# A change to a kernel

A Trainium2 kernel in raw Bass. Each change is traced through the code before it is run; then its result is given, and at the end why.

## The inputs

From the reference program:

~~~python
kernel_name = 'mk_gnn_ffn_d1_gnn_r32_bd2e38'
~~~

The reference program's inputs, by name, type and shape:

~~~text
x: float32 [3125, 256]
src: int32 [53125]
dst: int32 [53125]
L0_gnn_w: float32 [1]
L0_gnn_W1: float32 [64, 256]
L0_gnn_W2: float32 [32, 64]
L0_gnn_W3: float32 [256, 32]
L0_ffn_gamma: float32 [256]
L0_ffn_beta: float32 [256]
L0_ffn_Wr: float32 [256, 8]
L0_ffn_br: float32 [8]
L0_ffn_W1: float32 [8, 256, 512]
L0_ffn_b1: float32 [8, 512]
L0_ffn_W2: float32 [8, 512, 256]
L0_ffn_b2: float32 [8, 256]
~~~

## The kernel

This version passes the check below. Parts that the changes do not touch are left out, as marked.

~~~python
from contextlib import ExitStack
import concourse.bass as bass
from concourse import mybir
from concourse.alu_op_type import AluOpType as ALU
F32 = mybir.dt.float32
BF16 = mybir.dt.bfloat16
F16 = mybir.dt.float16
I32 = mybir.dt.int32
ACT = mybir.ActivationFunctionType
AX = mybir.AxisListType
P = 128
N = 3125
E = 53125
D = 256
T = 125
NT = N // T
G = 5
NG = NT // G
F1, F2 = 64, 32
EC = E // T
WD = 5
NQ = T // WD
NW = NT * NQ
CH = P
WC = WD * NT
WC2 = WC + 1
WB = 8
NBUF = 3
NC = -(-NQ // WB)
MAX_ROUNDS = -(-E // CH)
NX = 8
H = 512
KD, KH = D // P, H // P
NB = (2 * N + NX * (P - 1)) // P
MIN_QUADS = -(-(-(-2 * N // P)) // 4)
MAX_QUADS = NB // 4
EPS = 1e-5
MAGIC = 12582912.0
HALF_RANGE = 2048
NO_EDGE = -2.0e5
BIG = 3.0e38
def build(nc, x, src, dst, gnn_w, gW1, gW2, gW3, gamma, beta, Wr, br, W1, b1, W2, b2, out):
    ctx = ExitStack()
    with ctx:
        def sb(name, shape, dt, where=ctx):
            return where.enter_context(nc.sbuf_tensor(name, shape, dt))
        def sem(name):
            return ctx.enter_context(nc.semaphore(name))
        def ds(start, size):
            return bass.DynSlice(start, size)
        kl_dram = nc.dram_tensor("edge_key_lo", [E + CH, 2], F32, kind="Internal").ap()
        tok_dram = nc.dram_tensor("token_rows", [N, D], F32, kind="Internal").ap()
        pair_dram = nc.dram_tensor("pair_rows", [2 * N + NB * P, D], F32, kind="Internal").ap()
# ... lines 54 to 89 left out
        psum = ctx.enter_context(nc.psum_tensor("psum", [P, 8, 512], F32))
        acc = psum[:, 0:4, :].rearrange("p b c -> p (b c)")
        L = {n: sem("load_" + n) for n in ("dst", "src", "nextrow", "first", "small", "few", "experts")}
        x_in = [sem(f"load_x{g}") for g in range(NG)]
        c_pool, c_dve, c_pe = sem("const_pool"), sem("const_dve"), sem("const_pe")
        c_act, c_more, gW1_psum = sem("const_act"), sem("const_more"), sem("gW1_psum")
        link_dve, link_round, link_late = sem("link_dve"), sem("link_round"), sem("link_late")
        hi_got, kl_ready, kl_stored = sem("hi_got"), sem("kl_ready"), sem("kl_stored")
        crossing, rows_psum, rows_used = sem("crossing"), sem("rows_psum"), sem("rows_used")
        unsorted_dve, unsorted_pe = sem("unsorted_dve"), sem("unsorted_pe")
        start_dve, start_pe, size_dve, size_pe = sem("start_dve"), sem("start_pe"), sem("size_dve"), sem("size_pe")
        idx_ready, got_key = sem("idx_ready"), sem("got_key")
        rounds_ready = sem("rounds_ready")
        gW1_centred, var_ready, std_ready, rstd_ready, std_tried = sem("gW1_centred"), sem("var_ready"), sem("std_ready"), sem("rstd_ready"), sem("std_tried")
        xT_psum, xT_sb, z_psum, z_sb = sem("xT_psum"), sem("xT_sb"), sem("z_psum"), sem("z_sb")
        res_sum, zhi, zrest, zmid, zsplit = sem("res_sum"), sem("zhi"), sem("zrest"), sem("zmid"), sem("zsplit")
        keyT_psum, keyT_sb = sem("keyT_psum"), sem("keyT_sb")
        onehots, win_psum, win_sb = sem("onehots"), sem("win_psum"), sem("win_sb")
        at_in, applied, cts_pad = [[sem(f"at_in{i}_{k}") for k in range(2)] for i in range(NBUF)], sem("applied"), sem("cts_pad")
        y_ready, yT_psum, yT_sb = sem("y_ready"), sem("yT_psum"), sem("yT_sb")
        h2_psum, h2_sb, h3_psum = sem("h2_psum"), sem("h2_sb"), sem("h3_psum")
# ... lines 111 to 143 left out
        prep = ExitStack()
        edge_i = sb("edge_i", [T, 2, EC], I32, prep)
        next_i = sb("next_i", [T, 1], I32, prep)
        dst16 = sb("dst16", [T, EC + 1], F16, prep)
        ends = sb("ends", [T, 2], F32, prep)
        one16 = sb("one16", [T, 1], F16, prep)
# ... lines 150 to 152 left out
        next_f = sb("next_f", [T, 1], F32, prep)
        hi_f = sb("hi_f", [T, EC], F32, prep)
        kl_f = sb("kl_f", [T, EC, 2], F32, prep)
        inv = sb("inv", [T, 3], F32, prep)
        pad = sb("pad", [1, 2 * CH], F32, prep)
        cnt = sb("cnt", [T, 4, NG], F32, prep)
        junk = sb("junk", [T, EC], F32, prep)
        mean_w = sb("mean_w", [F1, 2], F32, prep)
        flag = sb("flag", [P, 2], F32, prep)
# ... lines 162 to 219 left out
        def chain(eng, s):
            st = {"base": 0, "n": 0}
            def done(ins):
                st["n"] += 1
                ins.then_inc(s, 1)
            def settle():
                eng.wait_ge(s, st["base"] + st["n"])
            def start(base):
                st["base"], st["n"] = base, 0
            return done, settle, start, st
        def spread(eng, to, from_, s):
            for p0, p1 in ((0, 112), (112, T)):
                eng.dma_start(to[p0:p1], from_[p0:p1]).then_inc(s, 16)
        def load_x(eng, g):
            spread(eng, res[:, g * G:(g + 1) * G, :], x_t[:, g * G:(g + 1) * G, :], x_in[g])
        PAIRS = ((0, 2), (2, 4), (4, 5))
        Z_BANK = (7, 0, 1, 2, 4)
        FILLED = [len(range(i, NT, NBUF)) for i in range(NBUF)]
        SHARES = ((0, 6), (6, 12), (12, 18), (18, NT))
        H3 = (6, 7, 0)
        TURN = (1, 2)
        ALL_BUT_LAST = NT - G
        halves = ((0, 3), (3, 5))
        SET = 5
        def at_count(r, i, par, half=1):
            return at_in[par][half], (r * FILLED[par] + i + 1) * 16
        PARTS = ((0, 12), (12, NT))
        def bank_of(c):
            return 4 + 2 * (c % 2)
        def fin(g):
            n = G * D
            flat = w1_sb[0:T].rearrange("p e k h -> p (e k h)")
            return flat[:, g * n:(g + 1) * n].rearrange("p (t d) -> p t d", t=G)
        edges_of = {n: v.rearrange("(p c) -> p c", c=EC) for n, v in (("dst", dst), ("src", src))}
        x_t = x.rearrange("(t p) d -> p t d", p=T)
        out_t = out.rearrange("(t p) d -> p t d", p=T)
# ... lines 256 to 258 left out
        def later_tiles(eng, body):
            with eng.Fori(0, (NT - 4) // NBUF) as i:
                for par in range(NBUF):
                    body(NBUF * i + NBUF + par, i + 1, par)
            body(NT - 1, (NT - 1) // NBUF, (NT - 1) % NBUF)
        def middle_quads(eng):
            return eng.value_load(quads_i[0:1, 0:1], min_val=MIN_QUADS - 3, max_val=MAX_QUADS - 3)
        def all_blocks(eng, middle, body):
            for b in range(8):
                body(b, b % 4, b // 4, False)
            with eng.Fori(2, middle + 2) as i:
                for j in range(4):
                    body(4 * i + j, j, i, False)
            for j in range(4):
                body(4 * (middle + 2) + j, j, middle + 2, True)
        def static(b):
            return isinstance(b, int)
        @block.sync
        def _(sp):
# ... lines 278 to 280 left out
            load_x(sp, 1)
            sp.dma_start(gW2_sb[:], gW2).then_inc(L["small"], 16)
            sp.dma_start(gW3_sb[:], gW3.rearrange("(a p) f -> p a f", p=P)).then_inc(L["small"], 16)
            sp.dma_start(b1_rows[:], b1.rearrange("e (c p) -> (e c) p", p=P)).then_inc(L["small"], 16)
            sp.wait_ge(kl_ready, 2)
            spread(sp, kl_dram[0:E, :].rearrange("(p c) k -> p (c k)", c=EC), kl_f[:].rearrange("p c k -> p (c k)"), kl_stored)
            sp.dma_start(kl_dram[E:E + CH, :].rearrange("(a c) k -> a (c k)", a=1), pad[:]).then_inc(kl_stored, 16)
            load_x(sp, 3)
            sp.dma_start(wr_sb[:], Wr.rearrange("(a p) e -> p a e", p=P)).then_inc(L["few"], 16)
            sp.dma_start(w_sb[:], gnn_w.rearrange("(a b) -> a b", a=1).broadcast_to([P, 1])).then_inc(L["few"], 16)
            for to, from_ in ((gamT, gamma), (betT, beta)):
                sp.dma_start(to[:], from_.rearrange("(k p) -> p k", p=P), allow_slow_non_contiguous=True).then_inc(L["few"], 16)
            sp.dma_start(br_sb[:], br.rearrange("(a d) -> a d", a=1).broadcast_to([T, NX])).then_inc(L["few"], 16)
            sp.wait_ge(cts_pad, 1)
            sp.wait_ge(rounds_ready, 1)
            n_rounds = sp.value_load(rounds_i[0:1, 0:1], min_val=1, max_val=MAX_ROUNDS)
            with sp.Fori(0, n_rounds) as r:
                def turn(kt, i, par, first=False):
                    sp.wait_ge(win_sb, r * NT * NC + (kt + 1) * NC)
                    sp.nop(nofuse=True)
                    sp.wait_ge(applied, SET + r * NT + (0 if first else kt - 2))
                    sp.nop(nofuse=True)
                    for half, (h0, h1) in enumerate(PARTS):
                        sp.dma_start_transpose(at[:, par, h0:h1, :], cts[:, par, h0:h1, :].rearrange(
                            "p h d -> p (h d)")).then_inc(at_in[par][half], 16)
                for kt in range(NBUF):
                    turn(kt, 0, kt, True)
                later_tiles(sp, turn)
            sp.wait_ge(y_ready, 1)
            sp.dma_start(w1_sb[:].rearrange("p e k h -> p (e k) h"),
                         W1.rearrange("e (k p) h -> p (e k) h", p=P)).then_inc(L["experts"], 16)
            sp.dma_start(w2_sb[:].rearrange("p e k h -> p (e k) h"),
                         W2.rearrange("e (k p) h -> p (e k) h", p=P)).then_inc(L["experts"], 16)
            sp.dma_start(b2_sb[:], b2.rearrange("(a e) h -> a e h", a=1).broadcast_to([P, NX, D])).then_inc(L["experts"], 16)
            for g in range(NG):
                sp.wait_ge(tok_norm, (g + 1) * G)
                spread(sp, tok_t[:, g * G:(g + 1) * G, :], tok[:, g * G:(g + 1) * G, :], tok_stored)
            sp.wait_ge(tok_stored, 32 * NG)
            sp.wait_ge(slots_ready, 1)
            lower = sp.value_load(low_quads[0:1, 0:1], min_val=1, max_val=MAX_QUADS)
            for i in range(4):
                sp.wait_ge(scattered[i], 16 * lower)
            for g in range(NG):
                spread(sp, tok[:, g * G:(g + 1) * G, :], pair_t[:, g * G:(g + 1) * G, 0, :], low_in[g])
            middle = middle_quads(sp)
            for i in range(4):
                sp.wait_ge(scattered[i], 16 * (middle + 3))
            for g in range(NG):
                spread(sp, fin(g), pair_t[:, g * G:(g + 1) * G, 1, :], fin_in[g])
        @block.gpsimd
        def _(pool):
            pool.iota(iota[:], pattern=[[1, P]], base=0, channel_multiplier=0,
                      allow_small_or_imprecise_dtypes=True).then_inc(c_pool, 1)
            pool.iota(part[:], pattern=[[0, 1]], base=0, channel_multiplier=1,
                      allow_small_or_imprecise_dtypes=True).then_inc(c_pool, 1)
            pool.iota(key_thr[:], pattern=[[NT * WD, NW]], base=-NT * HALF_RANGE, channel_multiplier=0,
                      allow_small_or_imprecise_dtypes=True).then_inc(c_pool, 1)
# ... lines 338 to 343 left out
            pool.memset(eps[:], EPS).then_inc(c_pool, 1)
            pool.memset(eps2[:], EPS * EPS).then_inc(c_pool, 1)
            pool.memset(pad[:], NO_EDGE).then_inc(c_pool, 1)
            pool.memset(start_f[:, NG:NG + 1], float(E)).then_inc(c_pool, 1)
            pool.memset(gW3T[:], 0.0).then_inc(c_more, 1)
            pool.memset(h2T[:].rearrange("p t n -> p (t n)"), 0.0).then_inc(c_more, 1)
            pool.memset(ones16[:], 1.0).then_inc(c_more, 1)
            pool.memset(zeros16[:], 0.0).then_inc(c_more, 1)
            pool.iota(tile1[:], pattern=[[1, NT]], base=1, channel_multiplier=0,
                      allow_small_or_imprecise_dtypes=True).then_inc(c_more, 1)
            pool.iota(ex_m8[:], pattern=[[0, NT], [1, NX]], base=-NX, channel_multiplier=0,
                      allow_small_or_imprecise_dtypes=True).then_inc(c_more, 1)
            pool.iota(count_up[:], pattern=[[1, P]], base=0, channel_multiplier=0,
                      allow_small_or_imprecise_dtypes=True).then_inc(c_more, 1)
            def gather_edges():
                for g in range(NG):
                    pool.indirect_dma_start(out=gath[:, g, :, :].rearrange("p c k -> p (c k)"), out_offset=None,
                                            in_=kl_dram,
                                            in_offset=bass.IndirectOffsetOnAxis(ap=start_i[:, g:g + 1], axis=0)
                                            ).then_inc(got_key, 16)
            pool.wait_ge(idx_ready, 1)
            pool.wait_ge(kl_stored, 48)
            gather_edges()
            pool.wait_ge(rounds_ready, 1)
            n_rounds = pool.value_load(rounds_i[0:1, 0:1], min_val=1, max_val=MAX_ROUNDS)
            with pool.Fori(0, n_rounds) as r:
                pool.wait_ge(idx_ready, r + 2)
                pool.wait_ge(keyT_psum, (r + 1) * 4)
                pool.wait_ge(applied, SET + r * NT + NT // 2)
                pool.nop(nofuse=True)
                gather_edges()
            def gather_column(b, j):
                pool.tensor_copy(gcol[:, j:j + 1], gidx[:, ds(b, 1)]).then_inc(gcol_ready, 1)
            def scatter_column(b, j, i):
                if not (static(b) and b < 4):
                    pool.wait_ge(scattered[j], 16 * i)
                pool.tensor_copy(scol[:, j:j + 1], sidx[:, ds(b, 1)]).then_inc(scol_ready, 1)
            def gather_block(b, j):
                pool.wait_ge(gcol_ready, b + 1)
                pool.nop(nofuse=True)
                pool.indirect_dma_start(out=xg[:, j, :], out_offset=None, in_=tok_dram,
                                        in_offset=bass.IndirectOffsetOnAxis(ap=gcol[:, j:j + 1], axis=0)
                                        ).then_inc(xg_in[j], 16)
            def scatter_block(b, j):
                pool.wait_ge(scol_ready, b + 1)
                pool.wait_ge(down_sb, b + 1)
                pool.nop(nofuse=True)
                pool.indirect_dma_start(out=pair_dram, out_offset=bass.IndirectOffsetOnAxis(ap=scol[:, j:j + 1], axis=0),
                                        in_=yb[:, j, :], in_offset=None).then_inc(scattered[j], 16)
            def block(b, j, i, last):
                scatters = not (static(b) and b < 2)
                if scatters:
                    scatter_column(b - 2, (j - 2) % 4, i if j >= 2 else i - 1)
                if not last:
                    pool.wait_ge(xgT_psum, b + 1)
                    gather_column(b + 4, j)
                    gather_block(b + 4, j)
                if scatters:
                    scatter_block(b - 2, (j - 2) % 4)
# ... lines 403 to 416 left out
        def _(act):
# ... lines 418 to 428 left out
            def copy_gW1T():
                act.wait_ge(gW1_psum, 1)
                act.copy(gW1T[:].rearrange("p k f -> p (k f)"), psum[:, 7, 0:2 * F1]).then_inc(c_act, 1)
            def copy_weights():
                act.wait_ge(c_pe, 1)
                act.copy(gW2T[:], psum[0:F1, 7, 2 * F1:2 * F1 + F2]).then_inc(c_act, 1)
                act.wait_ge(c_more, 2)
                act.copy(gW3T[0:F2, :], psum[0:F2, 7, 160:160 + D]).then_inc(c_act, 1)
                act.copy(b1T[:].rearrange("p e c -> p (e c)"), psum[:, 7, 416:416 + NX * KH]).then_inc(c_act, 1)
            def copy_xT(g):
                if g >= 2:
                    act.wait_ge(z_psum, g - 1)
                for i, (t0, t1) in enumerate(PAIRS):
                    n, k = (t1 - t0) * KD * T, g * len(PAIRS) + i
                    act.wait_ge(xT_psum, k + 1)
                    act.copy(xT[:, g % 2, i, 0:n], psum[:, 5 + k % 2, 0:n]).then_inc(xT_sb, 1)
            def deviation(g):
                act.wait_ge(var_ready, g + 1)
                act.activation(std[:, g * G:(g + 1) * G], mv[:, g * G:(g + 1) * G, 1], ACT.Sqrt,
                               bias=eps[0:T, :]).then_inc(std_ready, 1)
            def scale_z(g):
                grp = slice(g * G, (g + 1) * G)
                act.wait_ge(z_psum, g + 1)
                act.wait_ge(rstd_ready, g + 1)
                for i, t in enumerate(range(g * G, (g + 1) * G)):
                    act.activation(z[:, t, :], psum[0:T, Z_BANK[g], i * F1:(i + 1) * F1], ACT.Copy,
                                   scale=rstd[:, t:t + 1]).then_inc(z_sb, 1)
                act.wait_ge(z_sb, (g + 1) * G)
                act.copy(z3[:, grp, 0, :], z[:, grp, :]).then_inc(zhi, 1)
            def copy_mid(g):
                act.wait_ge(zrest, g + 1)
                act.copy(z3[:, g * G:(g + 1) * G, 1, :], zres[:, g * G:(g + 1) * G, :]).then_inc(zmid, 1)
# ... lines 461 to 472 left out
            act.wait_ge(rounds_ready, 1)
            n_rounds = act.value_load(rounds_i[0:1, 0:1], min_val=1, max_val=MAX_ROUNDS)
            with act.Fori(0, n_rounds) as r:
                for i, (w0, w1) in enumerate(((0, 4 * T), (4 * T, NW))):
                    act.wait_ge(keyT_psum, r * 4 + 2 + i + 1)
                    act.copy(keyT[:, 1, w0:w1, :], psum[:, 6 + i, 0:w1 - w0].unsqueeze(2).broadcast_to(
                        [P, w1 - w0, 2])).then_inc(keyT_sb, 1)
                def window(kt, par, c):
                    nw = min(WB, NQ - c * WB)
                    nb, wb = (2, WB // 2) if nw == WB else (1, nw)
                    bank = bank_of(c)
                    act.wait_ge(win_psum, 1 + r * NT * NC + kt * NC + c + 1)
                    d0 = c * WB * WD
                    act.copy(cts[:, par, :, d0:d0 + nw * WD].rearrange("p h (b d) -> p b h d", b=nb),
                             psum[:, bank:bank + nb, 0:wb * WC].rearrange("p b (d h) -> p b h d", h=NT)).then_inc(win_sb, 1)
                def tile(kt, i, par):
                    for half in range(2):
                        act.wait_ge(*at_count(r, i - 1, par, half))
                    for c in range(NC):
                        window(kt, par, c)
# ... lines 493 to 499 left out
            def relu_y(g):
                for h, (t0, t1) in enumerate(halves):
                    act.wait_ge(yT_psum, g * 2 + h + 1)
                    act.activation(y1T[:, t0:t1, :].rearrange("p t n -> p (t n)"), psum[0:F1, 4 + h, 0:(t1 - t0) * T],
                                   ACT.Relu).then_inc(yT_sb, 1)
            def relu_h2(g):
                for h, (t0, t1) in enumerate(halves):
                    act.wait_ge(h2_psum, g * 2 + h + 1)
                    act.activation(h2T[0:F2, t0:t1, :].rearrange("p t n -> p (t n)"), psum[0:F2, 4 + h, 0:(t1 - t0) * T],
                                   ACT.Relu).then_inc(h2_sb, 1)
            def deviation2(g):
                act.wait_ge(tok_var, g + 1)
                act.activation(std_2[:, g * G:(g + 1) * G], mv2[:, g * G:(g + 1) * G, 1], ACT.Sqrt,
                               bias=eps2[0:T, :], scale=1.0 + EPS).then_inc(tok_std, 1)
            def normalise2(g):
                act.wait_ge(tok_scale, g + 1)
                for t in range(g * G, (g + 1) * G):
                    act.activation(tok[:, t, :], res[:, t, :], ACT.Identity, bias=shift2[:, t:t + 1],
                                   scale=rstd2[:, t:t + 1]).then_inc(tok_norm, 1)
            def copy_tokT(g):
                for t in range(G):
                    act.wait_ge(tokT_psum, g * G + t + 1)
                    act.copy(tokT[:, :, t, :], psum[:, TURN[(g * G + t) % len(TURN)], 0:KD * T].rearrange(
                        "p (k n) -> p k n", k=KD)).then_inc(tokT_sb, 1)
# ... lines 524 to 545 left out
            def copy_w1(b, j):
                e = act.value_load(ebi[0:1, ds(b, 1)], min_val=0, max_val=NX - 1)
                if not (static(b) and b < 2):
                    act.wait_ge(up_psum, b - 1)
                act.copy(w1_now[:, j % 2, :, :].rearrange("p k h -> p (k h)"),
                         w1_sb[:, ds(e, 1), :, :].rearrange("p a k h -> p (a k h)")).then_inc(w1_copied, 1)
            copy_w1(0, 0)
            def block(b, j, i, last):
                if not (last and j == 3):
                    copy_w1(b + 1, j + 1)
                act.wait_ge(up_sb, b + 1)
                if not (static(b) and b < 2):
                    act.wait_ge(down_psum, b - 1)
                act.activation(hT[:, j % 2, :, :].rearrange("p k n -> p (k n)"),
                               up[:, j % 2, :, :].rearrange("p k n -> p (k n)"), ACT.Gelu).then_inc(gelu_sb, 1)
# ... lines 561 to 566 left out
        def _(pe):
            def keep_going(n, bank, c0):
                for _ in range(n):
                    pe.matmul(psum[:, bank, c0:c0 + 3 * P], later[:], later[:].unsqueeze(1).broadcast_to([P, 3, P]),
                              start=(bank != 3), stop=True, skip_group_check=(bank == 3))
            def turn_first_weights():
                pe.wait_ge(gW1_centred, 1)
                for k in range(KD):
                    last = pe.transpose(psum[:, 7, k * F1:(k + 1) * F1], gW1_sb[:, k * P:(k + 1) * P], ident[0:F1, 0:F1])
                last.then_inc(gW1_psum, 1)
            def turn_weights():
                pe.wait_ge(L["small"], 48)
                pe.wait_ge(z_sb, G)
                pe.transpose(psum[0:F1, 7, 2 * F1:2 * F1 + F2], gW2_sb[:], ident[0:F2, 0:F2])
                for k in range(KD):
                    pe.transpose(psum[0:F2, 7, 160 + k * P:160 + (k + 1) * P], gW3_sb[:, k, :], ident[:])
                last = pe.transpose(psum[:, 7, 416:416 + NX * KH], b1_rows[:], ident[0:NX * KH, 0:NX * KH])
                last.then_inc(c_pe, 1)
            def turn_x_rows(g):
                pe.wait_ge(x_in[g], 32)
                for i, (t0, t1) in enumerate(PAIRS):
                    n = g * len(PAIRS) + i
                    if n >= 2:
                        pe.wait_ge(xT_sb, n - 1)
                    for t in range(t0, t1):
                        for k in range(KD):
                            c = ((t - t0) * KD + k) * T
                            last = pe.transpose(psum[:, 5 + n % 2, c:c + T], res[:, g * G + t, k * P:(k + 1) * P], ident[0:T, 0:T])
                    last.then_inc(xT_psum, 1)
            def first_layer(g):
                for i, (t0, t1) in enumerate(PAIRS):
                    pe.wait_ge(xT_sb, g * len(PAIRS) + i + 1)
                    for t in range(t0, t1):
                        for k in range(KD):
                            c = ((t - t0) * KD + k) * T
                            last = pe.matmul(psum[0:T, Z_BANK[g], t * F1:(t + 1) * F1], xT[:, g % 2, i, c:c + T], gW1T[:, k, :],
                                             start=(k == 0), stop=(k == KD - 1))
                last.then_inc(z_psum, 1)
            def crossing_rows():
                pe.wait_ge(crossing, 2)
                for g in range(NG):
                    grp = slice(g * T, (g + 1) * T)
                    pe.matmul(psum[0:T, g, 0:EC + 1], crossed[:, grp], dst16[:], start=True, stop=True)
                    pe.matmul(psum[0:T, g, EC + 1:EC + 2], passed[:, grp], one16[:], start=True, stop=True).then_inc(rows_psum, 1)
            pe.wait_ge(c_dve, 2)
            keep_going(14, 7, 0)
            crossing_rows()
            turn_x_rows(0)
            turn_first_weights()
            pe.wait_ge(rows_used, 1)
            pe.wait_ge(unsorted_dve, 1)
            pe.matmul(psum[:, 3, 0:1], ones[0:T, :], inv[:, 2:3], start=True, stop=True).then_inc(unsorted_pe, 1)
            pe.wait_ge(c_act, 1)
            first_layer(0)
            turn_x_rows(1)
            first_layer(1)
            pe.wait_ge(start_dve, 1)
            pe.matmul(psum[0:NG, 3, P:P + T], start_f[:, 0:NG], ident[0:T, 0:T], start=True, stop=True)
            pe.matmul(psum[0:NG, 3, P + T:P + T + 1], start_f[0:1, 1:NG + 1], ident[0:1, 0:1],
                      start=True, stop=True).then_inc(start_pe, 1)
            turn_x_rows(2)
            first_layer(2)
            pe.wait_ge(size_dve, 1)
            pe.matmul(psum[0:1, 3, 0:NG], largest_size[:], ident[0:NG, 0:NG], start=True, stop=True).then_inc(size_pe, 1)
            turn_x_rows(3)
            first_layer(3)
            turn_x_rows(4)
            turn_weights()
            first_layer(4)
            pe.wait_ge(z_sb, NT)
            pe.wait_ge(rounds_ready, 1)
            pe.wait_ge(c_more, 7)
            for b in range(4):
                pe.matmul(psum[:, b, :], ones16[0:1, :], zeros16[:], start=True, stop=True).then_inc(applied, 1)
            for s_ in (applied, win_psum):
                pe.matmul(psum[:, 5, :], ones16[0:1, :], zeros16[:], start=True, stop=True).then_inc(s_, 1)
            pe.wait_ge(c_act, 4)
            n_rounds = pe.value_load(rounds_i[0:1, 0:1], min_val=1, max_val=MAX_ROUNDS)
            with pe.Fori(0, n_rounds) as r:
                pe.wait_ge(got_key, (r + 1) * 16 * NG)
                for a in range(2):
                    for g in range(NG):
                        last = pe.transpose(psum[:, 4 + 2 * a + g // 4, (g % 4) * T:(g % 4 + 1) * T], gath[:, g, :, a],
                                            ident[0:T, 0:T])
                        if g >= 3:
                            last.then_inc(keyT_psum, 1)
                keep_going(4, 3, F1)
                pe.wait_ge(keyT_sb, (r + 1) * 4)
                def window(kt, par, c, early):
                    if c < 2:
                        pe.wait_ge(onehots, (r * NT + kt) * 4 + 2 + 2 * c)
                    if not early:
                        pe.wait_ge(win_sb, r * NT * NC + kt * NC + c - 1)
                    for q in range(c * WB, min((c + 1) * WB, NQ)):
                        i = q - c * WB
                        last = pe.matmul(psum[:, bank_of(c) + i // 4, (i % 4) * WC:(i % 4 + 1) * WC],
                                         oh_lo[:, par, q, :], oh_col[:, par, q, 0:WC], start=True, stop=True)
                    last.then_inc(win_psum, 1)
                def apply(kt, i, par, c):
                    if c % 2 == 0:
                        pe.wait_ge(*at_count(r, i, par, c // 2))
                    for h in range(*SHARES[c]):
                        for k in range(3):
                            last = pe.matmul(acc[:, h * F1:(h + 1) * F1], at[0:T, par, h, :],
                                             z3[:, ds(kt, 1), k, :].rearrange("p a f -> p (a f)"),
                                             start=False, stop=True, skip_group_check=True)
                    if c == NC - 1:
                        last.then_inc(applied, 1)
                for kt in range(NBUF):
                    for c in range(NC):
                        window(kt, kt, c, kt == 0 and c < 2)
                        if kt < 2:
                            keep_going(1, 3, F1)
                        if kt == 2 and c == 0:
                            pe.wait_ge(zsplit, NG)
                        if kt >= 2:
                            apply(kt - 2, 0, kt - 2, c)
                def tile(kt, i, par):
                    for c in range(NC):
                        window(kt, par, c, False)
                        apply(kt - 2, i if par == 2 else i - 1, (par + 1) % NBUF, c)
# ... lines 688 to 692 left out
            def turn_y(g):
                pe.wait_ge(y_ready, g + 1)
                if g >= 1:
                    pe.wait_ge(h2_sb, 2 * g)
                for h, (t0, t1) in enumerate(halves):
                    for t in range(t0, t1):
                        last = pe.transpose(psum[0:F1, 4 + h, (t - t0) * T:(t - t0 + 1) * T], y1[:, g * G + t, :], ident[0:T, 0:T])
                    last.then_inc(yT_psum, 1)
            def second_layer(g):
                for h, (t0, t1) in enumerate(halves):
                    pe.wait_ge(yT_sb, g * 2 + h + 1)
                    pe.matmul(psum[0:F2, 4 + h, 0:(t1 - t0) * T], gW2T[:], y1T[:, t0:t1, :].rearrange("p t n -> p (t n)"),
                              start=True, stop=True).then_inc(h2_psum, 1)
            def third_layer(g):
                for i in range(len(H3)):
                    if g >= 1:
                        pe.wait_ge(h3_used, (g - 1) * len(H3) + i + 1)
                    for t in range(2 * i, min(2 * i + 2, G)):
                        pe.wait_ge(h2_sb, g * 2 + (1 if t < 3 else 2))
                        c = (t % 2) * D
                        last = pe.matmul(psum[0:T, H3[i], c:c + D], h2T[:, t, :], gW3T[:], start=True, stop=True)
                    last.then_inc(h3_psum, 1)
            def turn_tokens(g):
                for t in range(G):
                    i = g * G + t
                    pe.wait_ge(tok_norm, i + 1)
                    if i >= len(TURN):
                        pe.wait_ge(tokT_sb, i + 1 - len(TURN))
                    for k in range(KD):
                        last = pe.transpose(psum[:, TURN[i % len(TURN)], k * T:(k + 1) * T], tok[:, i, k * P:(k + 1) * P], ident[0:T, 0:T])
                    last.then_inc(tokT_psum, 1)
            def logits(g):
                if g == 0:
                    pe.wait_ge(bias_sb, 1)
                if g == NG - 1:
                    pe.wait_ge(logit_sb, 1)
                for t in range(G):
                    pe.wait_ge(tokT_sb, g * G + t + 1)
                    c = P + (g * G + t) * NX
                    for k in range(KD):
                        last = pe.matmul(psum[0:T, 3, c:c + NX], tokT[:, k, t, :], wr_gam[:, k, :], start=(k == 0), stop=(k == KD - 1))
                last.then_inc(logit_psum, 1)
# ... lines 735 to 767 left out
            def turn_x(b, j, i):
                pe.wait_ge(xg_in[j], 16 * (i + 1))
                if not (static(b) and b < 2):
                    pe.wait_ge(xgT_sb, b - 1)
                for k in range(KD):
                    last = pe.transpose(psum[:, 6 + j % 2, k * P:(k + 1) * P], xg[:, j, k * P:(k + 1) * P], ident[:])
                last.then_inc(xgT_psum, 1)
            def up_mm(b, j):
                pe.wait_ge(w1_copied, b + 1)
                pe.wait_ge(xgT_sb, b + 1)
                if not (static(b) and b < 2):
                    pe.wait_ge(up_sb, b - 1)
                for c in range(KH):
                    for k in range(KD):
                        last = pe.matmul(psum[:, j % 2, c * P:(c + 1) * P],
                                         w1_now[:, j % 2, k, c * P:(c + 1) * P],
                                         xgT[:, j % 2, k, :], start=(k == 0), stop=(k == KD - 1))
                last.then_inc(up_psum, 1)
            def down_mm(b, j):
                e = pe.value_load(ebi[0:1, ds(b, 1)], min_val=0, max_val=NX - 1)
                pe.wait_ge(gelu_sb, b + 1)
                if not (static(b) and b < 2):
                    pe.wait_ge(down_sb, b - 1)
                for k in range(KH):
                    last = pe.matmul(psum[:, 4 + j % 2, 0:D], hT[:, j % 2, k, :], w2_sb[:, ds(e, 1), k, :].rearrange("p a h -> p (a h)"),
                                     start=(k == 0), stop=(k == KH - 1))
                last.then_inc(down_psum, 1)
            turn_x(0, 0, 0)
            def expert_step(b, j, i, last):
                if not (last and j == 3):
                    turn_x(b + 1, (j + 1) % 4, i if j < 3 else i + 1)
                up_mm(b, j)
                if not (static(b) and b < 1):
                    down_mm(b - 1, (j - 1) % 4)
# ... lines 802 to 805 left out
        def _(dve):
            done, settle, start, st = chain(dve, link_dve)
            def floor_of(out, in_, add, scale):
                done(dve.tensor_scalar(out, in_, add, scale, ALU.add, ALU.mult))
                settle()
                done(dve.tensor_scalar(out, out, 0.5, MAGIC, ALU.subtract, ALU.add))
                settle()
                done(dve.tensor_scalar(out, out, MAGIC, None, ALU.subtract))
                settle()
            dve.wait_ge(c_pool, 2)
            dve.tensor_scalar(ident[:], iota[:], part[:], None, ALU.is_equal).then_inc(c_dve, 1)
            dve.tensor_scalar(later[:], iota[:], part[:], None, ALU.is_gt).then_inc(c_dve, 1)
            done(dve.memset(one16[:], 1.0))
            done(dve.memset(dst16[:, EC:EC + 1], 1.0))
            done(dve.memset(inv[:], 0.0))
            done(dve.memset(cnt[:], 0.0))
            dve.wait_ge(c_pool, 12)
            dve.wait_ge(L["dst"], 32)
            done(dve.tensor_scalar(dst16[:, 0:EC], edge_i[:, 0, :], -float(HALF_RANGE), None, ALU.add))
            settle()
            done(dve.tensor_scalar(ends[:, 0:1], dst16[:, 0:1], float(NT), None, ALU.mult))
            done(dve.tensor_scalar(ends[:, 1:2], dst16[:, EC - 1:EC], float(NT), None, ALU.mult))
            settle()
            done(dve.tensor_scalar(begun[:], key_thr[0:T, :], ends[:, 0:1], None, ALU.is_gt))
            dve.tensor_scalar(passed[:], key_thr[0:T, :], ends[:, 1:2], None, ALU.is_gt).then_inc(crossing, 1)
            settle()
            dve.wait_ge(crossing, 1)
            dve.tensor_tensor(crossed[:], begun[:], passed[:], ALU.subtract).then_inc(crossing, 1)
            dve.wait_ge(hi_got, 3)
            dve.scalar_tensor_tensor(kl_f[:, :, 0], dst16[:, 0:EC], float(NT), hi_f[:], ALU.mult, ALU.add).then_inc(kl_ready, 1)
            dve.scalar_tensor_tensor(kl_f[:, :, 1], hi_f[:], -float(T), edge_i[:, 1, :], ALU.mult, ALU.add).then_inc(kl_ready, 1)
            dve.wait_ge(L["first"], 16)
            done(dve.tensor_reduce(mean_w[:, 0:1], gW1_sb[:], AX.X, ALU.add))
            settle()
            done(dve.tensor_scalar(mean_w[:, 1:2], mean_w[:, 0:1], -1.0 / D, None, ALU.mult))
            settle()
            dve.tensor_scalar(gW1_sb[:], gW1_sb[:], mean_w[:, 1:2], None, ALU.add).then_inc(gW1_centred, 1)
            def moments(g):
                dve.wait_ge(x_in[g], 32)
                for t in range(g * G, (g + 1) * G):
                    done(dve.bn_stats(stats[:, t, :], res[:, t, :]))
                settle()
                for t in range(g * G, (g + 1) * G):
                    last = dve.bn_aggr(mv[:, t, :], stats[:, t, :])
                last.then_inc(var_ready, 1)
            def scales(g):
                dve.wait_ge(std_ready, g + 1)
                dve.reciprocal(rstd[:, g * G:(g + 1) * G], std[:, g * G:(g + 1) * G]).then_inc(rstd_ready, 1)
            done(dve.tensor_tensor(junk[0:T, 0:EC - 1], dst16[:, 0:EC - 1], dst16[:, 1:EC], ALU.is_gt))
            dve.wait_ge(L["nextrow"], 16)
            done(dve.tensor_scalar(next_f[0:T - 1, :], next_i[0:T - 1, :], -float(HALF_RANGE), None, ALU.add))
            settle()
            done(dve.tensor_reduce(inv[:, 0:1], junk[0:T, 0:EC - 1], AX.X, ALU.add))
            done(dve.tensor_tensor(inv[0:T - 1, 1:2], dst16[0:T - 1, EC - 1:EC], next_f[0:T - 1, :], ALU.is_gt))
            settle()
            dve.tensor_tensor(inv[:, 2:3], inv[:, 0:1], inv[:, 1:2], ALU.add).then_inc(unsorted_dve, 1)
            settle()
            moments(0)
            for g in range(NG):
                dve.wait_ge(rows_psum, g + 1)
                done(dve.tensor_scalar(junk[:], psum[0:T, g, 0:EC], dst_thr[:, g:g + 1], None,
                                       ALU.is_lt, ALU.add, accum_out=cnt[:, 0, g:g + 1]))
                settle()
            done(dve.tensor_tensor(cnt[:, 1, :], cnt[:, 0, :], psum[0:T, 0:NG, EC], ALU.mult))
            settle()
            dve.scalar_tensor_tensor(cnt[:, 2, :], psum[0:T, 0:NG, EC + 1], float(EC), cnt[:, 1, :], ALU.mult, ALU.add).then_inc(rows_used, 1)
            scales(0)
            dve.wait_ge(unsorted_pe, 1)
            done(dve.tensor_scalar(flag[:, 0:1], psum[:, 3, 0:1], 1.0, None, ALU.min))
            settle()
            done(dve.tensor_scalar(flag[:, 1:2], flag[:, 0:1], -1.0, 1.0, ALU.mult, ALU.add))
            settle()
            dve.wait_ge(rows_used, 1)
            dve.tensor_scalar(start_f[:, 0:NG], cnt[:, 2, :], flag[0:T, 1:2], None, ALU.mult).then_inc(start_dve, 1)
            dve.wait_ge(start_dve, 1)
            dve.tensor_copy(start_i[:], start_f[:, 0:NG]).then_inc(idx_ready, 1)
            moments(1)
            scales(1)
            moments(2)
            dve.wait_ge(start_pe, 1)
            done(dve.tensor_copy(start_row[:], psum[0:NG, 3, P:P + T + 1]))
            settle()
            done(dve.tensor_tensor(size_row[:], start_row[:, 1:T + 1], start_row[:, 0:T], ALU.subtract))
            settle()
            dve.tensor_reduce(largest_size[:], size_row[:], AX.X, ALU.max).then_inc(size_dve, 1)
            scales(2)
            def rest_of_hi(g):
                grp = slice(g * G, (g + 1) * G)
                dve.wait_ge(zhi, g + 1)
                dve.tensor_tensor(zres[:, grp, :], z[:, grp, :], z3[:, grp, 0, :], ALU.subtract).then_inc(zrest, 1)
            def rest_of_mid(g):
                grp = slice(g * G, (g + 1) * G)
                dve.wait_ge(zmid, g + 1)
                dve.tensor_tensor(z3[:, grp, 2, :], zres[:, grp, :], z3[:, grp, 1, :], ALU.subtract).then_inc(zsplit, 1)
            rest_of_hi(0)
            moments(3)
            dve.wait_ge(size_pe, 1)
            done(dve.tensor_reduce(rounds_f[:, 0:1], psum[0:1, 3, 0:NG], AX.X, ALU.max))
            settle()
            done(dve.tensor_scalar(rounds_f[:, 1:2], rounds_f[:, 0:1], flag[0:1, 1:2], None, ALU.mult))
# ... lines 906 to 922 left out
            dve.wait_ge(rounds_ready, 1)
            n_rounds = dve.value_load(rounds_i[0:1, 0:1], min_val=1, max_val=MAX_ROUNDS)
            done, settle, start, st = chain(dve, link_round)
            dve.wait_ge(got_key, 16 * NG)
            for par in range(NBUF):
                last = dve.memset(cts[:, par, :, T:P], 0.0)
            last.then_inc(cts_pad, 1)
            with dve.Fori(0, n_rounds) as r:
                start(r)
                dve.wait_ge(got_key, (r + 1) * 16 * NG)
                for i, (w0, w1) in enumerate(((0, 4 * T), (4 * T, NW))):
                    dve.wait_ge(keyT_psum, r * 4 + i + 1)
                    shape = [P, w1 - w0, 2]
                    dve.tensor_tensor(keyT[:, 0, w0:w1, :], psum[:, 4 + i, 0:w1 - w0].unsqueeze(2).broadcast_to(shape),
                                      key_thr[:, w0:w1].unsqueeze(2).broadcast_to(shape), ALU.subtract).then_inc(keyT_sb, 1)
                done(dve.tensor_scalar(start_f[:, 0:NG], start_f[:, 0:NG], float(CH), float(E), ALU.add, ALU.min))
                settle()
                dve.tensor_copy(start_i[:], start_f[:, 0:NG]).then_inc(idx_ready, 1)
                dve.wait_ge(keyT_sb, (r + 1) * 4)
                def onehot(kt, par, i):
                    to, a = ((oh_lo, 1), (oh_col, 0))[i % 2]
                    n = (P, WC2)[i % 2]
                    q0, q1 = ((0, NQ // 2 + 1), (NQ // 2 + 1, NQ))[i // 2]
                    shape = [P, q1 - q0, n // 2, 2]
                    keys = keyT[:, a, ds(kt * NQ + q0, q1 - q0), :]
                    counts = count_up[:, 0:n].rearrange("p (n w) -> p n w", w=2)
                    dve.tensor_tensor(to[:, par, q0:q1, :].rearrange("p q (n w) -> p q n w", w=2),
                                      counts.unsqueeze(1).broadcast_to(shape), keys.unsqueeze(2).broadcast_to(shape),
                                      ALU.is_equal).then_inc(onehots, 1)
                def tile(kt, i, par):
                    dve.wait_ge(win_psum, 1 + r * NT * NC + (kt - 2) * NC)
                    for k in range(4):
                        onehot(kt, par, k)
                for kt in range(NBUF):
                    for k in range(4):
                        onehot(kt, kt, k)
                later_tiles(dve, tile)
                dve.wait_ge(win_psum, 1 + (r + 1) * NT * NC)
                assert st["n"] == 1, st["n"]
            dve.wait_ge(got_key, (n_rounds + 1) * 16 * NG)
            done, settle, start, st = chain(dve, link_late)
            dve.wait_ge(L["few"], 80)
            done(dve.tensor_scalar(scale[:, 0, :], rstd[:], 1.0, None, ALU.add))
            done(dve.scalar_tensor_tensor(scale[:, 1, :], mv[:, :, 0], -1.0, rstd[:], ALU.mult, ALU.mult))
            settle()
            for t in range(NT):
                dve.tensor_scalar(res[:, t, :], res[:, t, :], scale[:, 0, t:t + 1], scale[:, 1, t:t + 1],
                                  ALU.mult, ALU.add).then_inc(res_sum, 1)
            dve.wait_ge(res_sum, NT)
            dve.wait_ge(applied, SET + n_rounds * NT)
            def y_group(g):
                dve.scalar_tensor_tensor(y1[:, g * G:(g + 1) * G, :].rearrange("p t f -> p (t f)"),
                                         z[:, g * G:(g + 1) * G, :].rearrange("p t f -> p (t f)"), w_sb[0:T, :],
                                         acc[0:T, g * G * F1:(g + 1) * G * F1], ALU.mult, ALU.add).then_inc(y_ready, 1)
            def residual_group(g):
                for i in range(len(H3)):
                    dve.wait_ge(h3_psum, g * len(H3) + i + 1)
                    for t in range(2 * i, min(2 * i + 2, G)):
                        c = (t % 2) * D
                        last = dve.scalar_tensor_tensor(res[:, g * G + t, :], psum[0:T, H3[i], c:c + D], 0.0,
                                                        res[:, g * G + t, :], ALU.max, ALU.add)
                    last.then_inc(h3_used, 1)
                dve.wait_ge(h3_used, (g + 1) * len(H3))
            def moments2(g):
                for t in range(g * G, (g + 1) * G):
                    done(dve.bn_stats(stats2[:, t, :], res[:, t, :]))
                settle()
                for t in range(g * G, (g + 1) * G):
                    last = dve.bn_aggr(mv2[:, t, :], stats2[:, t, :])
                last.then_inc(tok_var, 1)
            def scales2(g):
                grp = slice(g * G, (g + 1) * G)
                dve.wait_ge(tok_std, g + 1)
                done(dve.reciprocal(rstd2[:, grp], std_2[:, grp]))
                settle()
                dve.scalar_tensor_tensor(shift2[:, grp], mv2[:, grp, 0], -1.0, rstd2[:, grp], ALU.mult, ALU.mult).then_inc(tok_scale, 1)
# ... lines 999 to 1009 left out
            def top_two(t0, t1):
                ts, n = slice(t0, t1), t1 - t0
                shape = [T, n, NX]
                def over_experts(v):
                    return v.unsqueeze(2).broadcast_to(shape)
                def largest(v, m, a):
                    done(dve.tensor_reduce(m, v, AX.X, ALU.max))
                    settle()
                    done(dve.tensor_tensor(rt[0][:, ts, :], v, over_experts(m), ALU.is_equal))
                    settle()
                    done(dve.tensor_tensor(rt[1][:, ts, :], rt[0][:, ts, :], ex_m8[:, ts, :], ALU.mult))
                    settle()
                    done(dve.tensor_reduce(a, rt[1][:, ts, :], AX.X, ALU.min))
                    settle()
                def chosen(k, a):
                    done(dve.tensor_tensor(mask[:, k, ts, :], ex_m8[:, ts, :], over_experts(a), ALU.is_equal))
# ... lines 1026 to 1064 left out
            for k in range(2):
                done(dve.tensor_tensor(rt[k][:], mask[:, k, :, :], rt[3][:], ALU.mult))
                settle()
                done(dve.tensor_reduce(pos[:, k, :], rt[k][:], AX.X, ALU.add))
                done(dve.tensor_scalar(pair_no[:, k:k + 1], part[0:T, :], 2.0, float(k), ALU.mult, ALU.add))
            settle()
            floor_of(pblk[:], pos[:], 0.5, 1.0 / P)
            def twice(v):
                return v.unsqueeze(len(v.shape)).broadcast_to(list(v.shape) + [2])
# ... lines 1074 to 1081 left out
                def over(v, n):
                    return v.unsqueeze(2).broadcast_to([T, NT, n // 2, 2])
                def counts(n):
                    return count_up[0:T, 0:n].rearrange("p (n w) -> p n w", w=2).unsqueeze(1).broadcast_to([T, NT, n // 2, 2])
                def halves_of(v):
                    return v.rearrange("p t (n w) -> p t n w", w=2)
# ... lines 1088 to 1095 left out
            settle()
            done(dve.tensor_reduce(ebf[:], ebt[:], AX.X, ALU.add))
            floor_of(quads_f[:, 0:1], blk[0:1, 1, NX - 1:NX], 3.5, 0.25)
            done(dve.tensor_scalar(quads_i[:], quads_f[:, 0:1], -3.0, None, ALU.add))
# ... lines 1100 to 1126 left out
            done(dve.tensor_tensor(top[:, 7, :], top[:, 1, :], top[:, 4, :], ALU.is_lt))
            done(dve.tensor_tensor(top[:, 8, :], top[:, 1, :], top[:, 4, :], ALU.is_gt))
            settle()
            done(dve.reciprocal(top[:, 9, :], top[:, 0, :]))
# ... lines 1131 to 1140 left out
            def copy_x(b, j):
                dve.wait_ge(xgT_psum, b + 1)
                if not (static(b) and b < 2):
                    dve.wait_ge(up_psum, b - 1)
                for k in range(KD):
                    last = dve.tensor_scalar(xgT[:, j % 2, k, :], psum[:, 6 + j % 2, k * P:(k + 1) * P], gamT[:, k:k + 1],
                                             betT[:, k:k + 1], ALU.mult, ALU.add)
                last.then_inc(xgT_sb, 1)
            def add_b1(b, j):
                e = dve.value_load(ebi[0:1, ds(b, 1)], min_val=0, max_val=NX - 1)
                dve.wait_ge(up_psum, b + 1)
                if not (static(b) and b < 2):
                    dve.wait_ge(gelu_sb, b - 1)
                dve.tensor_tensor(up[:, j % 2, :, :], psum[:, j % 2, :].rearrange("p (c n) -> p c n", n=P),
                                  b1T[:, ds(e, 1), :].rearrange("p a c -> p (a c)").unsqueeze(2).broadcast_to([P, KH, P]),
                                  ALU.add).then_inc(up_sb, 1)
            def add_b2(b, j, i):
                e = dve.value_load(ebi[0:1, ds(b, 1)], min_val=0, max_val=NX - 1)
                dve.wait_ge(down_psum, b + 1)
                if not (static(b) and b < 4):
                    dve.wait_ge(scattered[j], 16 * i)
                dve.tensor_tensor(yb[:, j, :], psum[:, 4 + j % 2, 0:D], b2_sb[:, ds(e, 1), :].rearrange("p a h -> p (a h)"),
                                  ALU.add).then_inc(down_sb, 1)
            def expert_step(b, j, i, last):
                if not (last and j == 3):
                    copy_x(b + 1, (j + 1) % 4)
                add_b1(b, j)
                if not (static(b) and b < 1):
                    add_b2(b - 1, (j - 1) % 4, i if j >= 1 else i - 1)
# ... lines 1170 to 1173 left out
            def add_pair_rows(g, k, rows):
                for i in range(G):
                    t = g * G + i
                    last = dve.scalar_tensor_tensor(res[:, t, :], rows[:, i, :], wgt[:, t, k:k + 1], res[:, t, :],
                                                    ALU.mult, ALU.add)
                last.then_inc((fin_half, fin_done)[k], 1)
# ... lines 1180 to 1186 left out
_INS = ['x', 'src', 'dst', 'L0_gnn_w', 'L0_gnn_W1', 'L0_gnn_W2', 'L0_gnn_W3', 'L0_ffn_gamma', 'L0_ffn_beta',
        'L0_ffn_Wr', 'L0_ffn_br', 'L0_ffn_W1', 'L0_ffn_b1', 'L0_ffn_W2', 'L0_ffn_b2']
_OUTS = [((N, D), 'float32')]
def kernel(**inputs):
# ... lines 1191 to 1196 left out
    for name in _INS:
        a = _np.ascontiguousarray(inputs[name])
        arrays[f"in_{name}_dram"] = a
        args.append(nc.dram_tensor(f"in_{name}_dram", a.shape, _mybir.dt.from_np(a.dtype), kind="ExternalInput").ap())
    for i, (shape, dtype) in enumerate(_OUTS):
        dt = _mybir.dt.from_np(_np.dtype(dtype))
        args.append(nc.dram_tensor(f"out_{i}_dram", shape, dt, kind="ExternalOutput").ap())
# ... lines 1204 to 1207 left out
~~~

## The check

Each version is built for the chip and then run in the instruction-level simulator with its race detector on. The run must end, and the outputs must be finite and agree with the reference within bounds. A version can fail by a data race, a semaphore race, a deadlock, NaN or inf, wrong values, a read of memory that it has not written, or a refusal by the build. The simulator fills memory that was never written with NaN and refuses most reads of bytes that still belong to an earlier tile.

## Change 1, to the kernel above

~~~diff
--- before.py
+++ after.py
@@ -306,6 +306,8 @@
                 for kt in range(NBUF):
                     turn(kt, 0, kt, True)
                 later_tiles(sp, turn)
+            sp.wait_ge(got_key, (n_rounds + 1) * 16 * NG)
+            sp.nop(nofuse=True)
             sp.wait_ge(y_ready, 1)
             sp.dma_start(w1_sb[:].rearrange("p e k h -> p (e k) h"),
                          W1.rearrange("e (k p) h -> p (e k) h", p=P)).then_inc(L["experts"], 16)
@@ -369,7 +371,7 @@
             with pool.Fori(0, n_rounds) as r:
                 pool.wait_ge(idx_ready, r + 2)
                 pool.wait_ge(keyT_psum, (r + 1) * 4)
-                pool.wait_ge(applied, SET + r * NT + NT // 2)
+                pool.wait_ge(applied, SET + r * NT + NT)
                 pool.nop(nofuse=True)
                 gather_edges()
             def gather_column(b, j):
@@ -611,14 +613,15 @@
             pe.wait_ge(c_dve, 2)
             keep_going(14, 7, 0)
             crossing_rows()
+            keep_going(12, 7, 0)
             turn_x_rows(0)
             turn_first_weights()
+            pe.wait_ge(c_act, 1)
+            first_layer(0)
+            turn_x_rows(1)
             pe.wait_ge(rows_used, 1)
             pe.wait_ge(unsorted_dve, 1)
             pe.matmul(psum[:, 3, 0:1], ones[0:T, :], inv[:, 2:3], start=True, stop=True).then_inc(unsorted_pe, 1)
-            pe.wait_ge(c_act, 1)
-            first_layer(0)
-            turn_x_rows(1)
             first_layer(1)
             pe.wait_ge(start_dve, 1)
             pe.matmul(psum[0:NG, 3, P:P + T], start_f[:, 0:NG], ident[0:T, 0:T], start=True, stop=True)
@@ -831,6 +834,9 @@
             settle()
             dve.wait_ge(crossing, 1)
             dve.tensor_tensor(crossed[:], begun[:], passed[:], ALU.subtract).then_inc(crossing, 1)
+            done(dve.tensor_tensor(junk[0:T, 0:EC - 1], dst16[:, 0:EC - 1], dst16[:, 1:EC], ALU.is_gt))
+            settle()
+            done(dve.tensor_reduce(inv[:, 0:1], junk[0:T, 0:EC - 1], AX.X, ALU.add))
             dve.wait_ge(hi_got, 3)
             dve.scalar_tensor_tensor(kl_f[:, :, 0], dst16[:, 0:EC], float(NT), hi_f[:], ALU.mult, ALU.add).then_inc(kl_ready, 1)
             dve.scalar_tensor_tensor(kl_f[:, :, 1], hi_f[:], -float(T), edge_i[:, 1, :], ALU.mult, ALU.add).then_inc(kl_ready, 1)
@@ -851,11 +857,9 @@
             def scales(g):
                 dve.wait_ge(std_ready, g + 1)
                 dve.reciprocal(rstd[:, g * G:(g + 1) * G], std[:, g * G:(g + 1) * G]).then_inc(rstd_ready, 1)
-            done(dve.tensor_tensor(junk[0:T, 0:EC - 1], dst16[:, 0:EC - 1], dst16[:, 1:EC], ALU.is_gt))
             dve.wait_ge(L["nextrow"], 16)
             done(dve.tensor_scalar(next_f[0:T - 1, :], next_i[0:T - 1, :], -float(HALF_RANGE), None, ALU.add))
             settle()
-            done(dve.tensor_reduce(inv[:, 0:1], junk[0:T, 0:EC - 1], AX.X, ALU.add))
             done(dve.tensor_tensor(inv[0:T - 1, 1:2], dst16[0:T - 1, EC - 1:EC], next_f[0:T - 1, :], ALU.is_gt))
             settle()
             dve.tensor_tensor(inv[:, 2:3], inv[:, 0:1], inv[:, 1:2], ALU.add).then_inc(unsorted_dve, 1)
@@ -959,7 +963,6 @@
                 later_tiles(dve, tile)
                 dve.wait_ge(win_psum, 1 + (r + 1) * NT * NC)
                 assert st["n"] == 1, st["n"]
-            dve.wait_ge(got_key, (n_rounds + 1) * 16 * NG)
             done, settle, start, st = chain(dve, link_late)
             dve.wait_ge(L["few"], 80)
             done(dve.tensor_scalar(scale[:, 0, :], rstd[:], 1.0, None, ALU.add))
~~~

### Trace

1. Hunks in order.
 - SP: after the rounds loop, a wait on `got_key` for `(n_rounds + 1) * 16 * NG`, then a nop, ahead of `y_ready` and the expert loads.
 - Pool: the in-loop `applied` threshold moves from `+ NT // 2` to `+ NT`.
 - PE: `keep_going(12, 7, 0)` is added; `c_act`, `first_layer(0)` and `turn_x_rows(1)` go ahead of the `rows_used`/`unsorted_dve` waits and the bank 3 matmul.
 - DVE: the `junk` compare and the `inv[:, 0:1]` reduce go ahead of `hi_got`; a settle is added between them.
 - DVE: the `got_key` wait after the loop is removed.

2. SP wait: can it be met? Pool issues 5 gathers before the loop and 5 per round, 16 each: 80 * (n_rounds + 1). With n_rounds = 1 the target is 160, the exact total, so a partial completion cannot satisfy it. The Trainium skill's DMA page says only the full increment shows that data landed. SP has its own `n_rounds` register, loaded before the loop. No gather needs anything SP does after this point.

3. Pool threshold: does PE reach it without the next gather? `applied` gets 4 + 1 = 5 = `SET`, then one per tile at `c == NC - 1`. NC = ceil(25/8) = 4. Round 0 ends at 30, and the new wait is 5 + 0 + 25 = 30; round 1 ends at 55, wait 55. The lines applying the final tiles are left out, but DVE's printed wait `SET + n_rounds * NT` states the same total. Round r is fed by gather set r, already issued, so PE needs no new gather to get there. `keyT_psum` (r + 1) * 4 still protects `gath` from overwriting during the transposes. No cycle.

4. `keep_going(12, 7, 0)`: it writes bank 7, columns 0:384, with `start=True`. The same call already runs after `c_dve` 2, so `later` exists. Is anyone reading bank 7? The first printed reader, `copy_gW1T`, waits for `gW1_psum`, incremented later on PE. PE writes land in issue order per the Trainium skill's PSUM page, so the `turn_first_weights` transposes at 0:128 overwrite the filler. Closed.

5. `first_layer(0)` moved up: `Z_BANK[0]` is 7, columns 0:320; `c_act` 1 follows the ACT read of 0:128. DVE is meanwhile reading banks 0-4 of the crossing rows: no shared bank. `turn_x_rows(1)` uses n = 3, 4, 5, banks 6, 5, 6, gated by `xT_sb` 2, 3, 4. `first_layer(1)` writes bank 0, which DVE reads until `rows_used`; it remains behind that wait. The bank 3 matmul is behind it too.

6. Does the later unsorted matmul create a cycle? n = 5 needs the first copy of `copy_xT(1)`. DVE passes `moments(0)`, the counts and `scales(0)` before `unsorted_pe`, so ACT's `deviation(0)` can finish. Only `deviation(1)` ahead of `copy_xT(1)` would close a loop, since `moments(1)` comes after `unsorted_pe`. ACT's call order is left out; the printed lines show no cycle.

7. DVE compare moved up: `dst16` columns 0:424 of its 425 edges and 1:425 were settled before `ends`. The new settle separates the `junk` write from the reduce, which the Trainium skill's VectorE page requires, since DRAIN does not order a same-engine read-after-write. The `inv` memset was settled earlier; `inv[:, 0:1]` is settled again by the `mean_w` settles before the add. The number of `done` calls is unchanged. Could `junk` be scratch for the `hi_f` producer? That code is left out; no printed line uses it so.

8. Removed DVE wait: the last gathers now begin after all `applied`, so they overlap late DVE work. They write `gath` and read `start_i` and `kl_dram`. Printed late DVE writes include `scale`, `res`, `y1`, `stats2`, routing buffers; none names `gath` or `start_i`. PE, the reader of `gath`, is finished with it.

9. Could a late tensor share those bytes? `fin` and w1/w2/b2 are loaded by SP, behind the new wait; later SP stores are behind it too. DVE and ACT late writes are no longer ordered through `y_ready` after the gathers. If `y1`, `y1T` or routing buffers overlay `gath` or `start_i`, a race follows. The placements are left out, so this stays open.

10. Printed counts and bank orders all close. The riskiest access is the final gather into `gath` beside late writes; SP's `got_key` wait closes it for the expert loads, and distinct names are what is visible for the rest. A pass is forecast, with a data race through an unseen overlay as the main alternative.

Verdict before the run: it passes the check (chance of passing: 66 in 100).

### Result

The version passed the check.

## Why change 1 passed

A near version failed with a data race:

~~~text
PsumBankConflict: PSUM bank conflict (core 0): PE WRITE(psum) and the earlier Activation READ(psum) both use PSUM bank 5, partitions 0-31, and nothing orders them: the earlier instruction is Activation instruction #15 and engine PE is only synchronized with Activation instructions through #13.
Prior Instruction I-742 : ACT TensorCopy wait:S[xT_psum]>=3 out=[dt.float32@xT_set+1000:[[3000, 128], [1, 250]]] in=[dt.float32@psum_set+2560:[[4096, 128], [1, 250]]]  update:S[xT_sb]++1
[cut]
~~~

From that version to this one:

~~~diff
--- before.py
+++ after.py
@@ -617,5 +617,4 @@
             turn_x_rows(0)
             turn_first_weights()
-            keep_going(6, 5, 0)
             pe.wait_ge(c_act, 1)
             first_layer(0)
~~~

The easiest break was a PE write into a bank that ACT is still reading. Pair n = 2 of `turn_x_rows(0)` puts 250 columns into bank 5, and ACT copies them out after `xT_psum` reaches 3. By then PE has waited only for `xT_sb` 1.

The near version put `keep_going(6, 5, 0)` right after `turn_first_weights()`. It has no wait, so its bank 5 matmuls could meet that copy. The message fits: PE WRITE against an Activation READ of 250 columns at psum+2560, which is bank 5, by a copy waiting for `xT_psum` 3, while PE is synchronized only through Activation #13.

Here the next bank 5 write is n = 4 in `turn_x_rows(1)`. It comes after `pe.wait_ge(xT_sb, n - 1)`, which asks for 3. `first_layer(0)` has already waited for the same 3.

The added filler uses bank 7, whose first printed reader is `copy_gW1T`, held by `gW1_psum`. `first_layer(0)` reuses bank 7 only after `c_act` 1. `first_layer(1)` writes bank 0 only after `rows_used`.

The rule is in the message and the Trainium skill's PSUM page: two engines may not use one bank and quadrant unordered, whatever the columns.

On a chip. No chip run of this version is shown, and a pass in the simulator leaves that open.

The trace in hindsight. Steps 4 and 5 decided it: bank 7 has no pending reader, and n = 3, 4, 5 use banks 6, 5, 6 behind `xT_sb` 2, 3, 4. Step 6 is false in "Only `deviation(1)` ahead of `copy_xT(1)` would close a loop": `copy_mid(0)` waits for `zrest` 1, set by `rest_of_hi(0)`, which also follows `unsorted_pe`. That order would already have locked the earlier kernel.

Steps 6, 7 and 9 rested partly on left-out lines: ACT's call order, the producer of `hi_f`, and the placement of `gath` and `start_i`. The pass shows no cycle in ACT's order and no race reported on `junk` or on an overlay in the simulated run. The sizes are fixed constants, and the round count comes from the edge data; no run on edges that need another round count is shown.

To carry over. When filler matmuls are added or PE work is moved among PSUM banks, find the last other-engine reader of each bank written and the wait that PE has already passed for it. A wait that guards an earlier pair in that bank does not cover the latest one.
